# Early typed-row fetches of the last edge pass: issuing queue and pacing

A Trainium2 kernel in raw Bass, reviewed for correctness before it was run.

## The reference

~~~python
import numpy as np
import jax
import jax.numpy as jnp
def _softmax(x, axis=-1):
    return jax.nn.softmax(x, axis=axis)
def _gelu(x):
    return jax.nn.gelu(x, approximate=True)
def _silu(x):
    return jax.nn.silu(x)
def _sigmoid(x):
    return jax.nn.sigmoid(x)
def _layernorm(x, axis=-1, eps=1e-05):
    m = jnp.mean(x, axis=axis, keepdims=True)
    v = jnp.var(x, axis=axis, keepdims=True)
    return (x - m) / jnp.sqrt(v + eps)
def _scatter_add(tgt, idx, src, axis=0):
    return tgt.at[idx].add(src)
def _segment_sum(src, seg, n):
    return jax.ops.segment_sum(src, seg, n)
kernel_name = 'mk_gnn_preln_d2_gnn_r8_0d58ae'
def setup_inputs(seed: int=0):
    np.random.seed(seed)
    _w = jnp.asarray
    def _rec_inputs():
        import jax
        import jax.numpy as jnp
        _gk = jax.random.key(seed)
        x = -0.000202 + 1 * jax.random.normal(jax.random.fold_in(_gk, 1), (12500, 128), jnp.float32)
        src = jax.random.randint(jax.random.fold_in(_gk, 2), (400000,), 0, 12500, jnp.int32)
        dst = jnp.minimum((12500 * jax.random.uniform(jax.random.fold_in(_gk, 3), (400000,)) ** 2.0).astype(jnp.int32), 99999)
        _o = jnp.argsort(dst, stable=True)
        src = src[_o]
        dst = dst[_o]
        edge_type_16 = jax.random.randint(jax.random.fold_in(_gk, 12), (400000,), 0, 16, jnp.int32)
        edge_weight = jax.random.uniform(jax.random.fold_in(_gk, 13), (400000,), jnp.float32, 0.0, 1)
        return (x, src, dst, edge_type_16, edge_weight)
    x, src, dst, edge_type_16, edge_weight = _rec_inputs()
    def _L0_gnn_setup():
        import jax, jax.numpy as jnp
        import numpy as np
        N = 6250
        E = 80000
        D = 128
        NUM_LAYERS = 2
        key = jax.random.key(seed)
        k1, k2 = jax.random.split(key)
        emb = jax.random.normal(k1, (N, D), dtype=jnp.float32)
        edge_index = jax.random.randint(k2, (2, E), 0, N, dtype=jnp.int64)
        return {'emb': emb, 'edge_index': edge_index}
    _L0_gnn_all = _L0_gnn_setup()
    _L0_gnn_in = {k: v for k, v in _L0_gnn_all.items() if k in ()}
    del _L0_gnn_all
    def _L1_gnn_setup():
        import jax, jax.numpy as jnp
        import numpy as np
        N, E = (6250, 200000)
        IN_F, OUT_F = (128, 128)
        T, B = (16, 8)
        LN_EPS = 1e-05
        key = jax.random.key(seed)
        ks = jax.random.split(key, 6)
        x = jax.random.normal(ks[0], (N, IN_F), dtype=jnp.float32)
        edge_index = jax.random.randint(ks[1], (2, E), 0, N, dtype=jnp.int64)
        edge_type = jax.random.randint(ks[2], (E,), 0, T, dtype=jnp.int64)
        edge_weight = jnp.ones((E,), dtype=jnp.float32)
        weight = jax.random.normal(ks[3], (B, IN_F, OUT_F), dtype=jnp.float32) * 0.05
        alpha = jax.random.normal(ks[4], (T, B), dtype=jnp.float32) * 0.05
        bias = jnp.zeros((OUT_F,), dtype=jnp.float32)
        w_self = jax.random.normal(ks[5], (IN_F, OUT_F), dtype=jnp.float32) * 0.05
        ln_gamma = jnp.ones((OUT_F,), dtype=jnp.float32)
        ln_beta = jnp.zeros((OUT_F,), dtype=jnp.float32)
        return {'x': x, 'edge_index': edge_index, 'edge_type': edge_type, 'edge_weight': edge_weight, 'weight': weight, 'alpha': alpha, 'bias': bias, 'w_self': w_self, 'ln_gamma': ln_gamma, 'ln_beta': ln_beta}
    _L1_gnn_all = _L1_gnn_setup()
    _L1_gnn_in = {k: v for k, v in _L1_gnn_all.items() if k in ('weight', 'alpha', 'bias', 'w_self', 'ln_gamma', 'ln_beta')}
    del _L1_gnn_all
    return {'x': x, 'src': src, 'dst': dst, 'edge_type_16': edge_type_16, 'edge_weight': edge_weight, 'L1_gnn_weight': _L1_gnn_in['weight'], 'L1_gnn_alpha': _L1_gnn_in['alpha'], 'L1_gnn_bias': _L1_gnn_in['bias'], 'L1_gnn_w_self': _L1_gnn_in['w_self'], 'L1_gnn_ln_gamma': _L1_gnn_in['ln_gamma'], 'L1_gnn_ln_beta': _L1_gnn_in['ln_beta']}
def reference(x, src, dst, edge_type_16, edge_weight, L1_gnn_weight, L1_gnn_alpha, L1_gnn_bias, L1_gnn_w_self, L1_gnn_ln_gamma, L1_gnn_ln_beta):
    import jax
    import jax.numpy as jnp
    def _L0_gnn_ref(emb, edge_index):
        import jax, jax.numpy as jnp
        import numpy as np
        N = 6250
        E = 80000
        D = 128
        NUM_LAYERS = 2
        row, col = (edge_index[0], edge_index[1])
        n = emb.shape[0]
        ones = jnp.ones(row.shape[0], dtype=emb.dtype)
        deg = jax.ops.segment_sum(ones, col, num_segments=n)
        deg_inv_sqrt = jnp.where(deg > 0, jax.lax.rsqrt(deg), 0.0).astype(emb.dtype)
        norm = deg_inv_sqrt[row] * deg_inv_sqrt[col]
        x = emb
        out = x
        for _ in range(NUM_LAYERS):
            msgs = x[row] * norm[:, None]
            x = jax.ops.segment_sum(msgs, col, num_segments=n)
            out = out + x
        return out / (NUM_LAYERS + 1)
    def _L1_gnn_ref(x, edge_index, edge_type, edge_weight, weight, alpha, bias, w_self, ln_gamma, ln_beta):
        import jax, jax.numpy as jnp
        import numpy as np
        N, E = (6250, 200000)
        IN_F, OUT_F = (128, 128)
        T, B = (16, 8)
        LN_EPS = 1e-05
        n = x.shape[0]
        row, col = (edge_index[0], edge_index[1])
        deg = jax.ops.segment_sum(edge_weight, row, num_segments=n)
        norm_w = edge_weight / jnp.maximum(deg[row], 1e-12)
        W = jnp.einsum('tb,bio->tio', alpha, weight)
        h_all = jnp.einsum('ni,tio->tno', x, W)
        msgs = h_all[edge_type, col] * norm_w[:, None]
        h = jax.ops.segment_sum(msgs, row, num_segments=n)
        mu = jnp.mean(h, axis=-1, keepdims=True)
        var = jnp.mean((h - mu) ** 2, axis=-1, keepdims=True)
        h = (h - mu) * jax.lax.rsqrt(var + LN_EPS) * ln_gamma + ln_beta
        h = h + bias
        h = h + x @ w_self
        return h
    edge_index = jnp.stack([src, dst])
    h = jnp.maximum(_layernorm(x, axis=-1), 0.0)
    x = x + _L0_gnn_ref(h, edge_index)
    h = jnp.maximum(_layernorm(x, axis=-1), 0.0)
    x = x + _L1_gnn_ref(h, edge_index, edge_type_16, edge_weight, L1_gnn_weight, L1_gnn_alpha, L1_gnn_bias, L1_gnn_w_self, L1_gnn_ln_gamma, L1_gnn_ln_beta)
    return x
_drawn_inputs = setup_inputs
def setup_inputs(seed=0):
    import zlib
    import numpy as np
    out = dict(_drawn_inputs(seed))
    spreads = {'L1_gnn_bias': (0.0, 0.1), 'L1_gnn_ln_gamma': (1.0, 0.2), 'L1_gnn_ln_beta': (0.0, 0.1)}
    factors = {}
    for name, (base, spread) in spreads.items():
        noise = np.random.default_rng([zlib.crc32(name.encode()), seed]).standard_normal(out[name].shape)
        drawn = base * np.exp(spread * noise) if base else spread * noise
        out[name] = jnp.asarray(drawn.astype(out[name].dtype))
    for name, factor in factors.items():
        out[name] = (out[name] * factor).astype(out[name].dtype)
    return out
~~~

## The kernel before

This version passed the check below.

Parts that the change does not touch are left out, as marked.

~~~python
import numpy as np
import concourse.bass as bass
import concourse.mybir as mybir
from contextlib import ExitStack
F32 = mybir.dt.float32
BF16 = mybir.dt.bfloat16
I32 = mybir.dt.int32
U32 = mybir.dt.uint32
U16 = mybir.dt.uint16
ALU = mybir.AluOpType
ACT = mybir.ActivationFunctionType
AX = mybir.AxisListType
def after(engine, sem, value):
    if not isinstance(value, int) or value > 0:
        engine.wait_ge(sem, value)
class Links:
    def __init__(self, engine, sem):
        self.engine, self.sem, self.base, self.at = engine, sem, 0, 0
    def inc(self, instruction):
        instruction.then_inc(self.sem, 1)
        self.at += 1
    def wait(self):
# ... lines 23 to 26 left out
def sort_order(tiles, per_piece):
# ... lines 28 to 30 left out
    for k in range(1, max(depth) + 1):
        live = [p for p in range(len(pieces)) if depth[p] >= k]
        for d in range(k - 1, -1, -1):
            first = d == k - 1
            order = []
            for n, p in enumerate(live):
                if first:
                    if n == 0:
# ... lines 39 to 42 left out
            for kind, p in order:
                moved = (first and k >= 8 and kind == "flip") or (k >= 8 and d == 6)
                tasks.append((kind, p, k, d, moved, last.get(p, -1)))
                last[p] = len(tasks) - 1
    return pieces, depth, tasks, last
def build(nc, x, src, dst, etype, ew, weight, alpha, bias, w_self, gamma, beta, out):
    P = 128
    N, D = x.shape
    E = src.shape[0]
    BASES = weight.shape[0]
    TYPES = alpha.shape[0]
    N_BLOCKS = -(-N // P)
    N_PAD = N_BLOCKS * P
    LAST_ROWS = N - (N_BLOCKS - 1) * P
    CHUNKS = E // P
    EXTRA = N_BLOCKS - 1
    UNROLL = 8
    LEAD, SUM_BANKS = 4, 3
    STEPS = CHUNKS + EXTRA
    SPANS = -(-STEPS // P)
    NATC = -(-CHUNKS // P)
    NATW = NATC * P
    WHOLE = CHUNKS // P
    REST = CHUNKS - WHOLE * P
    GB = 7
    GROUPS = N_BLOCKS // GB
    GW = GB * P
    RING = GROUPS // 2
    HW = D + 1
    EPS = 1e-5
    SORT = 4
    GC = SORT * P
    GS = GC + EXTRA
    FULL = WHOLE // SORT
    LC = CHUNKS - FULL * GC
    LS = LC + EXTRA
    L_STEPS = FULL * GS + LS
    G_SPANS, L_SPANS = -(-GS // P), -(-LS // P)
    SLOTS = 32
    ORDER = list(range(FULL - 1)) + [FULL, FULL - 1]
    BEHIND = 4
    CREDIT = P
    HALF_SRC = N_BLOCKS // 2 * P
    PAD_KEY = float(np.array([8159 << 18], np.uint32).view(np.float32)[0])
    QT = 4
    LAG = EXTRA
    HELD = 16
    AHEAD_BLOCKS, AHEAD_AT, AHEAD_EVERY = 3, 18, 16
    NORM_AT = (8, 66, 76)
    BIAS_AT = 400
    SCALED_BY = 15
    BATCH = 8
    EARLY = list(range(SLOTS + 4, SLOTS + 4 + 3 * 544, 3))
    FETCH_LEAD = 12
    BATCHES = len(EARLY) // BATCH
    STAGES = SLOTS // BATCH
    assert E % P == 0 and D == P and 0 < REST < P and GROUPS * GB == N_BLOCKS
    assert GROUPS % 2 == 0 and N_BLOCKS % 2 == 0 and EXTRA <= P and LC == REST and TYPES == 16
    assert HALF_SRC % GW == 0 and GC % 4 == 0 and CHUNKS > SLOTS > BEHIND
    assert len(EARLY) == BATCHES * BATCH and BATCHES > STAGES and ORDER[:2] == [0, 1] and FULL > 2
    pieces, depth, tasks, last_task = sort_order(NATC, SORT)
    n_tasks = len(tasks)
    compares = [t for t in range(n_tasks) if tasks[t][0] == "compare"]
    nth_compare = {t: n for n, t in enumerate(compares)}
    moves = [t for t in range(n_tasks) if tasks[t][4]]
    nth_move = {t: n for n, t in enumerate(moves)}
    def parts_of(t):
        return 5 if tasks[t][0] == "compare" else 2 if tasks[t][2] == 7 else 1
    slots, slot_end = [], {}
    for t in range(n_tasks):
        for q in range(parts_of(t)):
            slots.append((t, q))
        slot_end[t] = len(slots) - 1
    n_pieces, key_ops, keys_from = len(pieces), 6, 8
    first_move = {keys_from + 2 * key_ops * (p + 1) + 10: p for p in range(n_pieces)}
    sort_from = keys_from + 2 * key_ops * n_pieces + 24
    move_at, at = {}, 0
    for t in moves:
        earlier = [u for u in compares if u < t]
        at = max(slot_end[tasks[t][5]] + 7, slot_end[earlier[-3]] + 1, at + 4)
        assert at + 3 < slot_end[t - 1], (t, tasks[t], at, slot_end[t - 1])
        move_at[sort_from + at] = (t, 0)
        move_at[sort_from + at + 2] = (t, 1)
    assert len(move_at) == 2 * len(moves)
    combine_at = sort_from + len(slots) + 16 - STEPS
    table_at = combine_at + TYPES * BASES + 8
    turn_at = {}
    for m in range(2, SPANS):
        for part, at in enumerate((8, 12, 16, 20, 24)):
            turn_at[0, P * (m - 2) + at] = (part, 0, m)
    group_at, at = {}, table_at
    for g in range(FULL + 1):
        for part in range(4):
            group_at[at] = (g, part)
            at += 6
        for m in range(G_SPANS if g < FULL else L_SPANS):
            for part in range(5):
                turn_at[1, at] = (part, g, m)
                at += 4
    ends_at = at + 8
    assert combine_at > 64 and ends_at + 100 < CHUNKS
    COUNTED = (0, 9, 12, GROUPS)
    c = ExitStack()
    with c:
        def sb(name, shape, dt=F32):
            return c.enter_context(nc.sbuf_tensor(name, shape, dt))
        def sem(name):
            return c.enter_context(nc.semaphore(name))
# ... lines 151 to 154 left out
        def dram(name, shape, dt=F32):
            return nc.dram_tensor(name, shape, dt, kind="Internal").ap()
# ... lines 157 to 161 left out
        typed_d = dram("typed_rows", (N_PAD * TYPES, D), I32)
        early_d = dram("early_rows", (len(EARLY) * P, D))
        base = sb("base", [P, 2 * NATW + N_BLOCKS * HW + HW])
        kw, Y = base[:, 0:2 * NATW], base[:, 2 * NATW:2 * NATW + N_BLOCKS * HW]
        Y_FIRST = 2 * NATW + N_BLOCKS * HW
        rings = sb("rings", [P, SLOTS * HW])
        ring3 = rings[:, :].rearrange("p (s f) -> p s f", f=HW)
        walk = sb("walk", [P, NATW + SPANS * P])
        tabs = sb("tabs", [P, 2 * L_STEPS])
# ... lines 171 to 180 left out
        lo, hi = (Y[:, k * NATW:k * NATW + NATC * n // 2].bitcast(BF16).rearrange("p (t n) -> p t n", n=n)
                  for k, n in enumerate((P, N_BLOCKS)))
        key_tmp = [work[:, (56 + 2 * k) * P:(58 + 2 * k) * P] for k in range(2)]
        low = 2 * NATW
# ... lines 185 to 213 left out
        O = sb("O", [P, UNROLL, P])
# ... lines 215 to 226 left out
        SUMS, AHEAD = 6, 3
# ... lines 228 to 233 left out
        HALF = GROUPS // 2
# ... lines 235 to 240 left out
        bank = [c.enter_context(nc.psum_tensor(f"bank{k}", [P, 512], F32)) for k in range(8)]
# ... lines 242 to 253 left out
        XS, RS = 4, 3
        x_or_early_loaded, res0_stored = several("x_or_early_loaded", XS), several("res0_stored", RS)
        x_total = [16 * ((GROUPS - k + XS - 1) // XS + (k == (GROUPS - 1) % XS)) for k in range(XS)]
        table_ready, table_stored = two("table_ready"), [sem(f"table_stored{k}") for k in range(RING)]
        y_cleared, res1_ready, biased = sems("y_cleared res1_ready biased")
        res0_loaded = several("res0_loaded", AHEAD)
        rows_gathered = several("rows_gathered", SLOTS)
        landed, slot_free = several("landed", 3), several("slot_free", 3)
        onehot_ready, step_summed, y_added = (several(n, 3) for n in ("onehot_ready", "step_summed", "y_added"))
        staged, masked, tasks_done, moved_k, moved_w, moved = \
# ... lines 264 to 272 left out
        y_zeroed, ones_set, blocks_stored, piece_ready = sems("y_zeroed ones_set blocks_stored piece_ready")
        early_stored = several("early_stored", STAGES)
        s_loaded, out_stored = sem("s_loaded"), sem("out_stored")
        scaled_rows, out_by_dve = sems("scaled_rows out_by_dve")
# ... lines 277 to 307 left out
        def group(g):
            return len(pieces[g]), (GC if g < FULL else LC), (GS if g < FULL else LS), g * GC, g * GS
        early_at = {n: r for r, n in enumerate(EARLY)}
        at_piece = {g: (sum(LC if h == FULL else GC for h in ORDER[:k]), sum(LS if h == FULL else GS for h in ORDER[:k]))
                    for k, g in enumerate(ORDER)}
        filled, landing_of, staging_of = [0] * SLOTS, [{}, {}, {}], {}
        for p in range(3):
            if p == 2:
                for r in range(len(EARLY)):
                    filled[r % SLOTS] += 16
                    staging_of[r] = filled[r % SLOTS]
            for n in range(CHUNKS):
                if p < 2 or n not in early_at:
                    filled[n % SLOTS] += 16
                    landing_of[p][n] = filled[n % SLOTS]
        def piece_of(n):
            return next(g for g in reversed(ORDER) if n >= at_piece[g][0])
# ... lines 325 to 334 left out
        def span_number(p, g, m):
            return m if p == 0 else SPANS + g * G_SPANS + m
        norm_ahead = {at + part: (g, part) for g, at in enumerate(NORM_AT) for part in range(GB if g < 2 else AHEAD_BLOCKS)}
        def self_of(b):
            return bank[(b + 1) % 2 if b < AHEAD_BLOCKS else 7][:, 0:D]
# ... lines 340 to 342 left out
        @block.sync
        def _(sp):
            def tiles_in(to, of, loaded):
                full = WHOLE * P
                sp.dma_start(to[0:REST, full:NATW], of[full * P:E].rearrange("(p e) -> p e", e=P)).then_inc(loaded, 16)
                sp.dma_start(to[:, 0:full].rearrange("p (t e) -> p t e", e=P),
                             of[0:full * P].rearrange("(t p e) -> p t e", p=P, e=P)).then_inc(loaded, 16)
            def x_in(g):
                k = g % XS
                after(sp, x_used, g - XS + 1)
                if g == GROUPS - 1:
                    sp.dma_start(grp[k][:, 0:GB - 1, :], rows_of(x, g, GB - 1)).then_inc(x_or_early_loaded[k], 16)
                    sp.dma_start(grp[k][0:LAST_ROWS, GB - 1, :], x[(N_BLOCKS - 1) * P:N, :]).then_inc(x_or_early_loaded[k], 16)
                else:
                    sp.dma_start(grp[k], rows_of(x, g)).then_inc(x_or_early_loaded[k], 16)
            sp.wait_ge(pads_set, 1)
            tiles_in(dst_a.bitcast(I32), dst, load[0])
            x_in(0)
            x_in(1)
            tiles_in(nat_s.bitcast(I32), src, load[1])
            x_in(2)
            x_in(3)
            sp.dma_start(alph[:, :], alpha.rearrange("t b -> (t b)").partition_broadcast(P)).then_inc(small_loaded, 16)
            sp.dma_start(wself, w_self).then_inc(small_loaded, 16)
            for k, v in enumerate((gamma, beta, bias)):
                sp.dma_start(rows[:, k, :], v.partition_broadcast(P)).then_inc(small_loaded, 16)
            sp.wait_ge(ends_ready, 1)
            sp.dma_start(ends[0][:, :].rearrange("o (t c) -> o t c", c=P // 2), end_w[:, :]).then_inc(row_loaded, 16)
            for g in range(GROUPS):
                sp.wait_ge(res0_ready, g + 1)
                sp.dma_start(rows_of(xres[0], g), grp[XS + g % RS]).then_inc(res0_stored[g % RS], 16)
                if g + XS < GROUPS:
                    x_in(g + XS)
            def relay(p):
                for k in range(CREDIT // 16):
                    sp.sem_inc(landed[p], 16)
                held_word = -1
                for n in range(CHUNKS + BEHIND):
                    if n < CHUNKS:
                        if n in landing_of[p]:
                            sp.wait_ge(rows_gathered[n % SLOTS], landing_of[p][n])
                        else:
                            r = early_at[n]
                            sp.wait_ge(x_or_early_loaded[r % XS], x_total[r % XS] + 16 * (r // XS + 1))
                        sp.sem_inc(landed[p], 1)
                    if p == 2 and n + FETCH_LEAD in early_at:
                        r, slot = early_at[n + FETCH_LEAD], (n + FETCH_LEAD) % SLOTS
                        sp.dma_start(ring3[:, slot, 0:D], early_d[r * P:(r + 1) * P, :]) \
                            .then_inc(x_or_early_loaded[r % XS], 16)
                    if p == 2 and n >= SLOTS and n % 8 == 0 and (n - SLOTS) // 8 < GROUPS:
                        g = (n - SLOTS) // 8
                        sp.dma_start(sums[g], rows_of(xres[1], node_group(g))).then_inc(s_loaded, 16)
                    m = n - BEHIND
                    if 0 <= m < CHUNKS - SLOTS and (m % 2 or m == CHUNKS - SLOTS - 1):
                        at = column(p, m)
                        if at // HELD != held_word:
                            held = several_words(mybir.EngineType.SP, ends[p // 2], at // HELD)
                            held_word = at // HELD
                        blk = field(held, at)
                        sp.wait_ge(step_summed[p], blk + (first_step(p, m) + 1))
                        sp.sem_inc(slot_free[p], 1 + m % 2)
            for p in range(2):
                for g in range(0 if p == 0 else GROUPS - 1, GROUPS):
                    sp.wait_ge(table_ready[p], g + 1)
                    sp.dma_start(rows_of(tabs_d[p], g), grp[g % RING]).then_inc(table_stored[g % RING], 16)
                if p == 1:
                    for k in range(RING):
                        sp.wait_ge(table_stored[k], 64)
                    sp.dma_start(wb, weight.rearrange("b i o -> i b o")).then_inc(load[4], 16)
                else:
                    for k in range(RING):
                        sp.wait_ge(table_stored[k], 32)
                    tiles_in(nat_e.bitcast(I32), etype, load[2])
                    tiles_in(nat_w, ew, load[3])
                    sp.wait_ge(row_loaded, 16)
                relay(p)
            for k in range(BATCHES):
                h = k % STAGES * BATCH
                for r in range(k * BATCH, (k + 1) * BATCH):
                    sp.wait_ge(rows_gathered[r % SLOTS], staging_of[r])
                sp.dma_start(early_d[k * BATCH * P:(k + 1) * BATCH * P, :].rearrange("(q p) f -> p q f", p=P),
                             ring3[:, h:h + BATCH, 0:D]).then_inc(early_stored[k % STAGES], 16)
            for k in range(STAGES):
                sp.wait_ge(early_stored[k], 16 * ((BATCHES - k + STAGES - 1) // STAGES))
            sp.wait_ge(row_loaded, 32)
            for k in range(3):
                sp.wait_ge(sums_stored[k], 16 * ((GROUPS - k + 2) // 3))
            sp.wait_ge(blocks_stored, N_BLOCKS)
            relay(2)
            for g in range(GROUPS - 2, GROUPS):
                sp.wait_ge(out_by_dve, g + 1)
                rows_out(sp, g)
            sp.wait_ge(out_stored, 16 * (GROUPS + 1))
        @block.gpsimd
        def _(pool):
# ... lines 438 to 443 left out
            pool.memset(zero[:, :], 0.0).then_inc(zero_made, 1)
            pool.memset(ring3[:, :, D:HW], 1.0).then_inc(ones_set, 1)
            need = [pool.value_load(dst[(g + 1) * GC * P - 1:(g + 1) * GC * P].unsqueeze(0), min_val=0, max_val=N - 1)
                    for g in range(piece_of(EARLY[-1]) + 1)]
            pool.wait_ge(chunk_ready, 1)
            for g in range(GROUPS):
                h = g % 3
                after(pool, rows_counted, g - 2)
                for b in range(GB):
                    pool.indirect_dma_start(drow[:, h, b, :], None, dst_rows,
                                            rows_at(chunk_u[:, g * GB + b:g * GB + b + 1])) \
                        .then_inc(dst_rows_loaded[h], 16)
            for p in range(2):
# ... lines 457 to 464 left out
                for n in range(CHUNKS):
                    after(pool, slot_free[p], n - SLOTS + 1)
                    pool.indirect_dma_start(ring3[:, n % SLOTS, 0:D], None, tabs_d[p], rows_at(src_t[:, n:n + 1])) \
                        .then_inc(rows_gathered[n % SLOTS], 16)
            for r, n in enumerate(EARLY):
                k, g = r // BATCH, piece_of(n)
                if r == 0 or piece_of(EARLY[r - 1]) != g:
                    pool.wait_ge(blocks_stored, (need[g] >> 7) + 1)
                    pool.sem_inc(piece_ready, 1)
                if r < SLOTS:
                    last = CHUNKS - 1 - (CHUNKS - 1 - r) % SLOTS
                    pool.wait_ge(step_summed[1], last + EXTRA + 1)
                elif r % BATCH == 0:
                    pool.wait_ge(early_stored[k % STAGES], 16 * (k // STAGES))
                pool.indirect_dma_start(ring3[:, r % SLOTS, 0:D].bitcast(I32), None, typed_d,
                                        rows_at(idx_s[:, column(2, n):column(2, n) + 1])) \
                    .then_inc(rows_gathered[r % SLOTS], 16)
            for n in range(CHUNKS):
                if n < SLOTS and n % BATCH == 0:
                    k = n // BATCH
                    pool.wait_ge(early_stored[k], 16 * ((BATCHES - k + STAGES - 1) // STAGES))
                if n == SLOTS:
                    pool.wait_ge(blocks_stored, N_BLOCKS)
                if n in early_at:
                    continue
                after(pool, slot_free[2], n - SLOTS + 1)
                pool.indirect_dma_start(ring3[:, n % SLOTS, 0:D].bitcast(I32), None, typed_d,
                                        rows_at(idx_s[:, column(2, n):column(2, n) + 1])) \
                    .then_inc(rows_gathered[n % SLOTS], 16)
        @block.tensor
        def _(pe):
# ... lines 496 to 504 left out
            pe.wait_ge(src_cast, 1)
            for n, j0 in enumerate(range(0, NATC, 4)):
                after(pe, edges_copied, n - 1)
                for j in range(j0, min(j0 + 4, NATC)):
                    w = P if j < WHOLE else REST
# ... lines 510 to 519 left out
            def key_move(p):
                a, b = pieces[p][0], pieces[p][-1] + 1
                pe.wait_ge(keys_made, p + 1)
                pe.wait_ge(load[3], 32)
                after(pe, moved, p)
                for of, to, made in ((nat_s, bank[6], moved_k), (nat_w, bank[7], moved_w)):
                    for j in range(a, b):
# ... lines 527 to 530 left out
            def move(t, which):
                p, before = tasks[t][1], tasks[t][5]
                a, to, made = (keys, bank[6], moved_k) if which == 0 else (wgts, bank[7], moved_w)
                if which == 0:
                    pe.wait_ge(tasks_done, before + 1)
                after(pe, moved, n_pieces + nth_move[t])
                v = flat(a, p)
                for q in range(len(pieces[p])):
                    tr = pe.transpose(to[:, q * P:(q + 1) * P], v[:, q * P:(q + 1) * P], ident[:, :])
                tr.then_inc(made, 1)
            def group_part(g, part):
                tiles = len(pieces[g])
                if part == 1:
                    pe.wait_ge(tasks_done, n_tasks)
                    pe.wait_ge(moved, n_pieces + len(moves))
                    pe.wait_ge(below_made, g + 1)
                    after(pe, turn_ready, g)
                    v = flat(keys, g)
                    for q in range(tiles):
# ... lines 550 to 557 left out
            def turn_part(p, part, g, m):
# ... lines 559 to 561 left out
                if part == 1:
                    pe.wait_ge(reach_made, n + 1)
                    after(pe, span_done, n)
                    pe.matmul(bank[3][:, 0:P], ones_sq[0:EXTRA, :], reach[0:EXTRA, :], start=True, stop=True) \
                        .then_inc(blocks_made, 1)
                elif part == 3:
                    pe.wait_ge(sel_made, n + 1)
                    mm = pe.matmul(bank[3][:, P:2 * P], minus_p[0:EXTRA, :], reach[0:EXTRA, :], start=True, stop=False)
                    for i, (k, q) in enumerate(sources):
                        mm = pe.matmul(bank[3][:, P:2 * P], chunk_rows[:, q * P:(q + 1) * P], sel[:, k, :],
                                       start=False, stop=i == len(sources) - 1)
                    if p:
                        v = flat(wgts, g)
                        for i, (k, q) in enumerate(sources):
                            mm = pe.matmul(bank[3][:, 2 * P:3 * P], v[:, q * P:(q + 1) * P], sel[:, k, :],
                                           start=i == 0, stop=i == len(sources) - 1)
                    mm.then_inc(rel_made, 1)
            def step(p, s, word_at, landing, o, to, width):
# ... lines 580 to 582 left out
                due = left + (landing + 1 - N_BLOCKS + CREDIT)
                slot = (due + (-CREDIT - 1) % SLOTS) % SLOTS
                if s == 0 or p == 2 and s % 2 == 0:
                    pe.wait_ge(onehot_ready[p], min(s + 2, STEPS if p < 2 else L_STEPS))
                elif s % 2 == 0:
                    pe.wait_ge(y_added[p], s - 1)
                pe.wait_ge(landed[p], due)
                pe.matmul(to[:, 0:width], O[:, o, :], rings[:, bass.ds(slot * HW, width)],
                          start=True, stop=True).then_inc(step_summed[p], 1)
            word = [None]
# ... lines 593 to 597 left out
            for p in range(2):
                for s in range(STEPS if p == 0 else CHUNKS):
                    if s % P == 0 and p == 0:
                        pe.wait_ge(span_done, s // P + 1)
                    step(p, s, s, s, s % LEAD, bank[s % SUM_BANKS], D)
                    if p == 0 and s in first_move:
                        key_move(first_move[s])
                    if p * STEPS + s in move_at:
                        move(*move_at[p * STEPS + s])
                    if p and s in group_at:
                        group_part(*group_at[s])
                    if (p, s) in turn_at:
                        turn_part(p, *turn_at[p, s])
                    if p and s == ends_at:
                        pe.wait_ge(span_done, span_number(1, FULL, L_SPANS))
                        pe.transpose(bank[3][0:NATC, 0:P], end_f, ident[:, :]).then_inc(ends_turned, 1)
            def transposed(b):
                pe.wait_ge(h_written[1], b + 1)
                after(pe, ht_copied, b - 1)
                pe.transpose(bank[b % 2][:, 0:P], Y[:, b * HW:b * HW + D], ident[:, :]).then_inc(ht_made, 1)
            pe.wait_ge(wmat_made, 1)
# ... lines 619 to 633 left out
            def self_product(b):
                after(pe, self_added, b)
                pe.matmul(self_of(b), h_tr[:, b % 2, :], wself, start=True, stop=True).then_inc(products_done, 1)
            for i in range(LAG):
                edge_step(i)
                b, k = divmod(i - AHEAD_AT, AHEAD_EVERY)
                if 0 <= b < AHEAD_BLOCKS:
                    if k == 0:
                        after(pe, self_added, b)
                        transposed(b)
                    elif k % 2 == 0 and k // 2 <= QT:
                        typed_product(b, k // 2 - 1)
                    elif k == 2 * QT + 2:
# ... lines 647 to 665 left out
        def _(act):
# ... lines 667 to 685 left out
            for g in range(GROUPS):
                roots(0, g)
                normalised(0, g, grp[g % XS])
                if g < -(-NATC // 4):
                    src_copied(g)
# ... lines 691 to 723 left out
            for t in range(n_tasks):
                at = sort_from + slot_end[t] - parts_of(t) + 1
                while tables_out < GROUPS - 1 and at > CHUNKS + GB * (tables_out + 1) + 4:
                    act.wait_ge(table_ready[1], tables_out + 1)
                    act.dma_start(rows_of(tabs_d[1], tables_out), grp[tables_out % RING]) \
# ... lines 729 to 733 left out
            def turned(b):
                act.wait_ge(ht_made, b + 1)
                after(act, products_done, b - 1)
                act.copy(h_tr[:, b % 2, :], bank[b % 2][:, 0:P]).then_inc(ht_copied, 1)
            def block_normalised(b):
# ... lines 739 to 743 left out
            def res_in(g):
                after(act, res1_ready, g - AHEAD + 1)
                act.dma_start(xin[g % AHEAD], rows_of(xres[0], g)).then_inc(res0_loaded[g % AHEAD], 16)
            def typed_out(b):
# ... lines 748 to 751 left out
            def sums_out(g):
                act.wait_ge(self_added, GB * (g + 1))
                after(act, sums_stored[g % 3], 16 * (g // 3))
                act.dma_start(rows_of(xres[1], g), x1[g % SUMS]).then_inc(sums_stored[g % 3], 16)
            for k in range(RS):
# ... lines 757 to 762 left out
            res_in(AHEAD)
            for i in range(GB):
                block_normalised(i)
            for b in range(AHEAD_BLOCKS):
                turned(b)
                for q in (0, 2):
                    act.wait_ge(typed_made, QT * b + q + 1)
                    act.copy(typed[b % 3][:, q * 512:(q + 1) * 512], bank[2 + q][:, :]).then_inc(typed_by_act, 1)
                typed_out(b)
            for b in range(AHEAD_BLOCKS):
                act.wait_ge(typed_stored[b % 3], 16 * (b // 3 + 1))
                act.sem_inc(blocks_stored, 1)
            roots(1, 1)
            res_in(AHEAD + 1)
            for b in range(AHEAD_BLOCKS):
                block_normalised(b + GB)
            turned(AHEAD_BLOCKS)
            for b in range(AHEAD_BLOCKS, N_BLOCKS):
                g = b // GB
                if b + 1 < N_BLOCKS:
                    turned(b + 1)
                if b + GB < N_BLOCKS:
                    block_normalised(b + GB)
                if b % GB == 3 and g + 2 < GROUPS:
                    roots(1, g + 2)
                if b % GB == GB - 1:
                    act.copy(Y[:, g * GB * HW:(g + 1) * GB * HW], zero[:, 0:1].to_broadcast([P, GB * HW])) \
                        .then_inc(y_zeroed, 1)
                act.wait_ge(typed_stored[b % 3], 16 * (b // 3))
                if b >= AHEAD_BLOCKS + 3:
                    act.sem_inc(blocks_stored, 1)
                for q in (0, 2):
                    act.wait_ge(typed_made, QT * b + q + 1)
                    act.copy(typed[b % 3][:, q * 512:(q + 1) * 512], bank[2 + q][:, :]).then_inc(typed_by_act, 1)
                    if q == 0 and b > AHEAD_BLOCKS:
                        typed_out(b - 1)
                    if q == 0 and g and b % GB == 1:
                        sums_out(g - 1)
                if b % GB == 3 and g + AHEAD + 2 < GROUPS:
                    res_in(g + AHEAD + 2)
            typed_out(N_BLOCKS - 1)
            sums_out(GROUPS - 1)
            for b in range(N_BLOCKS - 3, N_BLOCKS):
                act.wait_ge(typed_stored[b % 3], 16 * (b // 3 + 1))
                act.sem_inc(blocks_stored, 1)
            for g in range(GROUPS):
                n = slice(g * GB, (g + 1) * GB)
                root(var_ready[2], root_ready[2], g + 1, last_s[:, n])
                act.wait_ge(scales_ready[2], g + 1)
                for b in range(GB):
                    y, n = y_group(g)[:, b, 0:D], g * GB + b
                    t = act.activation(y, y, ACT.Identity, bias=last_b[:, n:n + 1], scale=last_s[:, n:n + 1])
                t.then_inc(scaled_rows, 1)
                if 0 < g < GROUPS - 1:
                    act.wait_ge(out_by_dve, g)
                    rows_out(act, g - 1)
        @block.vector
        def _(dve):
            link = Links(dve, dve_done)
            def wide(a, n=P):
                return a.unsqueeze(len(a.shape)).to_broadcast([*a.shape, n])
            rest = slice(WHOLE * P, NATW)
            link(dve.memset(dst_a[:, rest].bitcast(I32), -1))
            dve.sem_inc(pads_set, 1)
            dve.wait_ge(iotas_made, 3)
            link.inc(dve.tensor_copy(node_f[:, :], node_i))
            link.inc(dve.tensor_copy(iota_f[:, :], iota_i))
            link.inc(dve.memset(signs[:, 0:1], 1))
            link(dve.tensor_copy(part_f[:, :], part_i[:, :]))
            pf = part_f[:, 0:1]
            link.inc(dve.tensor_scalar(ident[:, :], iota_f[:, :], pf, None, ALU.is_equal))
            link.inc(dve.tensor_scalar(upto, iota_f[:, :], pf, None, ALU.is_ge))
            link.inc(dve.memset(ones_sq[:, :], 1.0))
            link.inc(dve.memset(minus_p[:, :], -float(P)))
            link.inc(dve.tensor_scalar(last_p[:, :], pf, float(P - 1), None, ALU.is_equal))
            link.inc(dve.tensor_scalar(part_1[:, :], pf, 1.0, None, ALU.add))
            for k in range(2):
                link.inc(dve.tensor_scalar(back[:, k:k + 1], pf, -1.0, float(k * P), ALU.mult, ALU.add))
            link.inc(dve.tensor_single_scalar(signs[:, 0:1], signs[:, 0:1], 31, ALU.logical_shift_left))
            link.inc(dve.tensor_single_scalar(signs[:, 1:2], part_i[:, 0:1], 31, ALU.logical_shift_left))
            link.wait()
            link.inc(dve.tensor_tensor(signs[:, 2:3], signs[:, 0:1], signs[:, 1:2], ALU.bitwise_xor))
            link.inc(dve.tensor_scalar(shift, iota_f[:, :], pf, 1.0, ALU.subtract, ALU.is_equal))
            link(dve.tensor_scalar(wrap, iota_f[:, :], 0.0, last_p[:, 0:1], ALU.is_equal, ALU.mult))
            dve.sem_inc(consts_ready, 1)
            dve.wait_ge(load[0], 32)
            d3 = dst_a.bitcast(I32).rearrange("p (t e) -> p t e", e=P)
            link.inc(dve.tensor_single_scalar(first_i[:, 0, :], d3[:, :, 0], 7, ALU.arith_shift_right))
            link.inc(dve.tensor_single_scalar(first_i[:, 1, :], d3[:, :, 0], P - 1, ALU.bitwise_and))
            link(dve.tensor_single_scalar(first_i[:, 2, :], d3[:, :, P - 1], 7, ALU.arith_shift_right))
            link(dve.tensor_copy(first_f[:, :, :], first_i[:, :, :]))
# ... lines 854 to 881 left out
            def pack_ends(p, of):
                after(dve, row_loaded, 16 * p)
                link(dve.tensor_tensor(end_t, of, end_mask[:, p, :], ALU.max))
                w2 = end_t.rearrange("t (n k) -> t n k", k=2)
# ... lines 886 to 918 left out
            def moments(g):
                k = g % XS
                if g == GROUPS - 1:
                    dve.wait_ge(x_or_early_loaded[k], 16 * (g // XS) + 32)
                else:
                    dve.wait_ge(x_or_early_loaded[k], 16 * (g // XS + 1))
                after(dve, h_written[0], g - 1)
                statistics(0, g, grp[k], D)
                variances(0, g)
            def residual(g):
                dve.wait_ge(h_written[0], g + 1)
                after(dve, res0_stored[g % RS], 16 * (g // RS))
                link(dve.scalar_tensor_tensor(grp[XS + g % RS], y_group(g)[:, :, 0:D], 1.0 / 3.0, grp[g % XS],
                                              ALU.mult, ALU.add))
                dve.sem_inc(x_used, 1)
# ... lines 934 to 962 left out
            def table(p, scale, first=0, end=GROUPS):
                for g in range(first, end):
                    after(dve, table_stored[g % RING], 16 * (2 * p + g // RING))
                    dve.tensor_tensor(grp[g % RING], y_group(g)[:, :, 0:D],
                                      wide(scale[:, g * GB:(g + 1) * GB]), ALU.mult).then_inc(table_ready[p], 1)
# ... lines 968 to 1028 left out
            def key_part(u, k):
# ... lines 1030 to 1046 left out
                link.inc(op)
                if k == key_ops - 1 and (u % 2 or 2 * u + 1 >= NATC):
                    link.wait()
                    dve.sem_inc(keys_made, 1)
# ... lines 1051 to 1065 left out
            def turn_part(p, part, g, m):
                n = span_number(p, g, m)
                sources = span_sources(p, g, m)
                if part == 0:
                    after(dve, rel_made, n)
                    link(dve.tensor_scalar(reach[0:EXTRA, :], iota_f[0:EXTRA, :], float(P * m), turn[0:EXTRA, 0:1],
                                           ALU.add, ALU.is_ge))
# ... lines 1073 to 1138 left out
            for p in range(2):
# ... lines 1140 to 1144 left out
                def y_step(s, of):
                    y = block_at(p, s, D)
                    after(dve, y_added[p], s)
                    dve.tensor_tensor(y, y, of[:, 0:D], ALU.add).wait_op(step_summed[p], s + 1, "sem-ge") \
                        .then_inc(y_added[p], 1)
                    if s + LEAD < STEPS:
                        onehot(s + LEAD)
                for s in range(STEPS if p == 0 else CHUNKS):
                    y_step(s, bank[s % SUM_BANKS])
                    k = s - keys_from
                    if p == 0 and 0 <= k < 2 * key_ops * n_pieces and 2 * (k // (2 * key_ops)) + k % 2 < -(-NATC // 2):
                        key_part(2 * (k // (2 * key_ops)) + k % 2, k % (2 * key_ops) // 2)
                    if p == 0 and s > CHUNKS and (s - CHUNKS) % GB == 0:
# ... lines 1158 to 1292 left out
_INS = ["x", "src", "dst", "edge_type_16", "edge_weight", "L1_gnn_weight", "L1_gnn_alpha", "L1_gnn_bias",
        "L1_gnn_w_self", "L1_gnn_ln_gamma", "L1_gnn_ln_beta"]
def kernel(**inputs):
# ... lines 1296 to 1299 left out
    for name in _INS:
        a = np.ascontiguousarray(inputs[name])
        arrays[f"in_{name}"] = a
        args.append(nc.dram_tensor(f"in_{name}", a.shape, mybir.dt.from_np(a.dtype), kind="ExternalInput").ap())
    x = args[0]
    o = nc.dram_tensor("out_0", x.shape, F32, kind="ExternalOutput").ap()
# ... lines 1306 to 1309 left out
~~~

## The change

In the last pass, 544 of the 3125 chunks are gathered ahead of time, staged in `early_d`, and read back into ring slots by plain loads. The change takes these loads out of the Sync engine's `relay(2)` loop, where they were issued twelve chunks ahead. They go to the Activation engine's queue, which is idle until the first group of the last normalisation. Each load is now issued as soon as `slot_free[2]` says its ring slot is free, so the relay does less work and the loads run further ahead.

~~~diff
--- before.py
+++ after.py
@@ -92,9 +92,8 @@
     BIAS_AT = 400
     SCALED_BY = 15
     BATCH = 8
     EARLY = list(range(SLOTS + 4, SLOTS + 4 + 3 * 544, 3))
-    FETCH_LEAD = 12
     BATCHES = len(EARLY) // BATCH
     STAGES = SLOTS // BATCH
     assert E % P == 0 and D == P and 0 < REST < P and GROUPS * GB == N_BLOCKS
     assert GROUPS % 2 == 0 and N_BLOCKS % 2 == 0 and EXTRA <= P and LC == REST and TYPES == 16
@@ -384,12 +383,8 @@
                         else:
                             r = early_at[n]
                             sp.wait_ge(x_or_early_loaded[r % XS], x_total[r % XS] + 16 * (r // XS + 1))
                         sp.sem_inc(landed[p], 1)
-                    if p == 2 and n + FETCH_LEAD in early_at:
-                        r, slot = early_at[n + FETCH_LEAD], (n + FETCH_LEAD) % SLOTS
-                        sp.dma_start(ring3[:, slot, 0:D], early_d[r * P:(r + 1) * P, :]) \
-                            .then_inc(x_or_early_loaded[r % XS], 16)
                     if p == 2 and n >= SLOTS and n % 8 == 0 and (n - SLOTS) // 8 < GROUPS:
                         g = (n - SLOTS) // 8
                         sp.dma_start(sums[g], rows_of(xres[1], node_group(g))).then_inc(s_loaded, 16)
                     m = n - BEHIND
@@ -804,8 +799,14 @@
             sums_out(GROUPS - 1)
             for b in range(N_BLOCKS - 3, N_BLOCKS):
                 act.wait_ge(typed_stored[b % 3], 16 * (b // 3 + 1))
                 act.sem_inc(blocks_stored, 1)
+            for k in range(STAGES):
+                act.wait_ge(early_stored[k], 16 * ((BATCHES - k + STAGES - 1) // STAGES))
+            for r, n in enumerate(EARLY):
+                after(act, slot_free[2], n - SLOTS + 1)
+                act.dma_start(ring3[:, n % SLOTS, 0:D], early_d[r * P:(r + 1) * P, :]) \
+                    .then_inc(x_or_early_loaded[r % XS], 16)
             for g in range(GROUPS):
                 n = slice(g * GB, (g + 1) * GB)
                 root(var_ready[2], root_ready[2], g + 1, last_s[:, n])
                 act.wait_ge(scales_ready[2], g + 1)
~~~

## The check

The check is the build for the chip, then a run in the instruction-level simulator with its race detector on. The run must end, and the outputs must be finite and agree with the reference within bounds. The ways it can end:

A. it passes
B. a data race: two accesses to the same memory (SBUF, PSUM or DRAM) that nothing orders, a PSUM bank conflict among them
C. a semaphore race: a wait that different increments can meet, or an increment or clear that is not ordered with a wait and can change what the wait sees
D. deadlock or hang: instructions wait on each other for ever, whether the build finds the cycle, the simulator stops, or the run times out
E. NaN or inf turns up in an output or on the way
F. wrong values: finite, but they differ from the reference by more than the check allows
G. a read of memory that was never written or still holds another tile's data, or an access out of bounds
H. the build refuses the kernel: no space, an operand or instruction that the hardware rules do not allow, or a check of the builder such as low-precision accumulation
I. the chip stops the program with an error

## The review, before the run

Sizes: CHUNKS = 3125, N_BLOCKS = 98, GROUPS = 14, SLOTS = 32, XS = 4. EARLY is n = 36, 39, ..., 1665, so 544 loads. BATCHES = 68 and STAGES = 4.

**Engine order and deadlock.** ACT reaches the new loop after its last `blocks_stored` increments, so `relay(2)` can start.
- The load for n waits for `slot_free[2]` >= n - 31. SP raises it to that value at m = n - 32 or n - 31, by relay iteration n - 27 at the latest, well before it waits for chunk n.
- The last wait is 1634, and the semaphore ends at 3093.
- The final ACT loop now starts after the load for n = 1665. The last piece in ORDER starts at chunk 5*512 + 53 = 2613, and no group is complete before that.
- Previously ACT went straight to the group-0 `root(var_ready[2], ...)` here, so nothing earlier needs ACT. No cycle found.

**DRAM `early_d`.** SP's stores write it and ACT's loads read it. ACT waits for all four `early_stored[k]` totals, 16*17 each. Safe.

**Ring slots.** The slot of chunk n was last read by PE for chunk n - 32.
- SP waits for `step_summed[p]` and then does `sp.sem_inc(slot_free[p], 1 + m % 2)`. ACT waits on that count, so the overwrite is ordered.
- Chunks 0 to 31 are gathered by Pool and freed the same way. Pool skips early chunks, so no slot has two writers for one chunk.
- The load writes columns 0:D only, so the ones column is untouched. Shapes and dtypes of the load are unchanged.

**`slot_free[2]` with a second waiter.** SP is the only incrementer and the value only rises. Safe.

**`x_or_early_loaded[r % XS]`.** This place deserves the least trust. The totals are right: `x_total` is 64, 80, 48, 48, and each early load adds 16. What matters is how many loads may be in flight on one semaphore.

The relay waits for one particular load: `sp.wait_ge(x_or_early_loaded[r % XS], x_total[r % XS] + 16 * (r // XS + 1))`.

In the old code, iteration n first waited for load r and then issued the load for n + 12. With a spacing of three chunks, that is load r + 4, the next user of the same semaphore. The wait for r therefore always preceded the issue of r + 4. At most four loads were in flight, one on each of the four semaphores. `FETCH_LEAD = 12` and XS = 4 fitted exactly.

In the new code only the ring slot paces the load:
- r = 0, n = 36, semaphore 0: issued when `slot_free[2]` >= 5.
- r = 4, n = 48, semaphore 0: issued when `slot_free[2]` >= 17, which SP reaches at m = 17, iteration 21.
- r = 8, n = 60, semaphore 0: issued when `slot_free[2]` >= 29, which SP reaches at m = 29, iteration 33.
- SP waits for r = 0 (value 64 + 16 = 80) only at iteration 36. By then it has raised `slot_free[2]` to 32, enough for r = 0 to 9.

Three loads may thus be adding to semaphore 0 before the wait for the first. Nothing orders load 4's increments after that wait. The value 80 can be met by part of load 0's sixteen increments plus some of load 4's, or by load 4 alone. SP would then do `sp.sem_inc(landed[p], 1)`, and PE could read slot 4 before load 0 had landed.

Issuing all the loads from one ACT queue does not help. The Trainium skill's DMA page says completion is not FIFO per issuing engine. It also says two in-flight DMAs on one semaphore can satisfy a wait early, and asks for one semaphore per in-flight slot. In this kernel `rows_gathered` per slot and `early_stored` per stage follow that rule.

**Numerics.** The arithmetic is unchanged. If every load landed in time, the values would match the previous version. An unordered ring read is a possible second symptom, but the ambiguous wait comes before it.

Chances: A 9%, B 9%, C 76%, D 3%, E 0.5%, F 1%, G 0.5%, H 0.5%, I 0.5%.

Forecast: C

## The result

The version failed with a semaphore race.

~~~text
SemaphoreRace: SP (I-38676) waits for semaphore $142 x_or_early_loaded_0 >= 80, which can be met by Activation (I-283186) (incremented it to 80) and also by Activation (I-283202) (incremented it to 112): on hardware the wait may pass after either.
~~~

## The repair

A later version passed the same check. Against the failing version:

~~~diff
--- before.py
+++ after.py
@@ -798,18 +798,20 @@
             typed_out(N_BLOCKS - 1)
             sums_out(GROUPS - 1)
             for b in range(N_BLOCKS - 3, N_BLOCKS):
                 act.wait_ge(typed_stored[b % 3], 16 * (b // 3 + 1))
                 act.sem_inc(blocks_stored, 1)
             for k in range(STAGES):
                 act.wait_ge(early_stored[k], 16 * ((BATCHES - k + STAGES - 1) // STAGES))
             for r, n in enumerate(EARLY):
                 after(act, slot_free[2], n - SLOTS + 1)
+                if r >= XS:
+                    act.wait_ge(landed[2], CREDIT + EARLY[r - XS] + 1)
                 act.dma_start(ring3[:, n % SLOTS, 0:D], early_d[r * P:(r + 1) * P, :]) \
                     .then_inc(x_or_early_loaded[r % XS], 16)
             for g in range(GROUPS):
                 n = slice(g * GB, (g + 1) * GB)
                 root(var_ready[2], root_ready[2], g + 1, last_s[:, n])
                 act.wait_ge(scales_ready[2], g + 1)
                 for b in range(GB):
                     y, n = y_group(g)[:, b, 0:D], g * GB + b
                     t = act.activation(y, y, ACT.Identity, bias=last_b[:, n:n + 1], scale=last_s[:, n:n + 1])
~~~

## Why

The fault is in the new Activation loop, where the only wait per load is for its ring slot:

`after(act, slot_free[2], n - SLOTS + 1)`

Four semaphores serve the loads in turn through `x_or_early_loaded[r % XS]`. The relay wants one particular load: `sp.wait_ge(x_or_early_loaded[r % XS], x_total[r % XS] + 16 * (r // XS + 1))`.

For semaphore 0, `x_total[0]` is 64, so the wait for r = 0 (n = 36) is for 80, the value in the message. Loads r = 0, 4 and 8 take the semaphore to 80, 96 and 112 in issue order.

Sync's releases let all three be issued before that wait:
- `slot_free[2]` rises by two at each odd m, with m = n - 4.
- r = 0 needs 5, r = 4 (n = 48) needs 17 and r = 8 (n = 60) needs 29.
- Sync releases for 29 at m = 29, which is iteration 33.
- When it waits at iteration 36, `slot_free[2]` is 32.
- The next user, r = 12 (n = 72), needs 41 and cannot have been issued.

So 112 is the highest value the semaphore can reach before the wait, and it is the second value in the message. The two Activation instructions are therefore r = 0 and r = 8. The gap of 16 in their numbers agrees: each trip issues one wait and one DMA, and eight trips lie between them.

The deleted block had ordered this. At iteration n it came after the wait for chunk n and fetched chunk `n + FETCH_LEAD`. Twelve chunks at a spacing of three are four loads, which is XS. Load r + 4 was therefore issued only after Sync's wait for load r had passed, and each semaphore had at most one load in flight.

The repair adds `if r >= XS:` and `act.wait_ge(landed[2], CREDIT + EARLY[r - XS] + 1)`. The relay first adds CREDIT = 128 to `landed[2]`, then one per chunk, each after its wait for that chunk. For r = 4 the value is 128 + 36 + 1 = 165, which Sync reaches just after its wait for r = 0 has passed. Load 4 cannot start earlier, so only load 0 can supply the 80. The same holds for each later load on each semaphore.

This is a cure: it restores the missing order and leaves every count and threshold alone. It also restores the old distance of twelve chunks for r >= 4. For those loads the `slot_free[2]` wait is already met when the new wait passes; it still paces r = 0 to 3.

Unrelated to the fault are the `early_stored` waits, which order the DRAM reads, the slot reuse through `slot_free[2]`, and the removal of the now unused constant. Moving the loads to Activation's queue is not wrong in itself, since the repair keeps them there.

The message does not show whether any slot was read too early in this run. It also does not show why 112 is named and 96 is not, or how many later waits would have been reported. Giving each load in flight its own semaphore is another possible cure (not run).

## On a chip

Yes, it could do harm on a chip. The Trainium skill's page "DMA: Bandwidth & Descriptors" says a DMA's semaphore is raised piecemeal by up to 16 engines, and that two DMAs in flight on one semaphore can let a wait pass with data still missing, which was observed on trn2. Here the relay would then raise `landed[2]`, and TensorE could multiply partly stale rows from the ring slot and give wrong sums; this kernel was not shown running on a chip.

## The review in hindsight

The review was right, in both the cause and the letter. The deciding step compared what paced the loads before and after: "The wait for r therefore always preceded the issue of r + 4", against "In the new code only the ring slot paces the load". It then put numbers on r = 0, 4 and 8 and on the value of `slot_free[2]` at iteration 36. Three loads of 16 on a base of 64 give 112, the value in the message.

One detail is too loose. The review says 80 can be met "by load 4 alone". The DMA page it cites says each engine takes descriptors in ring order, and that its semaphore write lands only after that engine's earlier writes. Both loads come from one queue and move 128 partitions, so both should use all 16 engines. The route that page supports is the mixture, in which fast engines finish load 4 while a slow one still owes part of load 0. The forecast does not depend on this point.

## What to carry to other kernels

When a DMA moves to another engine or gets a new pacing condition, list what the old position ordered, including waits that merely came earlier in the same loop. For each shared completion semaphore, count how many DMAs can be in flight before the wait for the first one. If there is more than one and the wait is for fewer than all of them, hold back the next issue until that wait has passed, or give each DMA in flight its own semaphore. A wait that protects the buffer does not by itself protect the semaphore's count.
